# A change to a kernel

A Trainium2 kernel in Tile for eight cores. Each change is traced through the code before it is run; then its result is given, and at the end why.

## The inputs

From the reference program:

~~~python
kernel_name = 'mk_xattn_seq_d2_seqx_r4_f9a3ee'
~~~

The reference program's inputs, by name, type and shape, before any split over the cores:

~~~text
x: bfloat16 [128, 128, 256]
ctx_1024: bfloat16 [128, 128, 256]
mask_1x1xSxS2_fk1: bfloat16 [1, 1, 128, 128]
mask_Bx1x1xS2_fk0: bfloat16 [128, 1, 1, 128]
L0_xattn_mask: bfloat16 [256, 256]
L0_xattn_wq: bfloat16 [128, 16, 3]
L0_xattn_wk: bfloat16 [128, 16, 3]
L0_xattn_wv: bfloat16 [128, 16, 3]
L0_xattn_gamma: bfloat16 [128]
L0_xattn_beta: bfloat16 [128]
L1_xattn_mha1_wq: bfloat16 [256, 256]
L1_xattn_mha1_bq: bfloat16 [256]
L1_xattn_mha1_wk: bfloat16 [256, 256]
L1_xattn_mha1_bk: bfloat16 [256]
L1_xattn_mha1_wv: bfloat16 [256, 256]
L1_xattn_mha1_bv: bfloat16 [256]
L1_xattn_mha1_wo: bfloat16 [256, 256]
L1_xattn_mha1_bo: bfloat16 [256]
L1_xattn_mha2_wq: bfloat16 [256, 256]
L1_xattn_mha2_bq: bfloat16 [256]
L1_xattn_mha2_wk: bfloat16 [256, 256]
L1_xattn_mha2_bk: bfloat16 [256]
L1_xattn_mha2_wv: bfloat16 [256, 256]
L1_xattn_mha2_bv: bfloat16 [256]
L1_xattn_mha2_wo: bfloat16 [256, 256]
L1_xattn_mha2_bo: bfloat16 [256]
L1_xattn_ffn_w1: bfloat16 [256, 1024]
L1_xattn_ffn_b1: bfloat16 [1024]
L1_xattn_ffn_w2: bfloat16 [1024, 256]
L1_xattn_ffn_b2: bfloat16 [256]
L1_xattn_ln1_g: bfloat16 [256]
L1_xattn_ln1_b: bfloat16 [256]
L1_xattn_ln2_g: bfloat16 [256]
L1_xattn_ln2_b: bfloat16 [256]
L1_xattn_ln3_g: bfloat16 [256]
L1_xattn_ln3_b: bfloat16 [256]
~~~

## The kernel

This version passes the check below.

~~~python
from concourse import bass, mybir
from concourse.masks import make_identity
F32 = mybir.dt.float32
BF = mybir.dt.bfloat16
ACT = mybir.ActivationFunctionType
ALU = mybir.AluOpType
AX = mybir.AxisListType
NU = 8
LAG = 7
SHIFT2 = 30.0
SUM_LO, SUM_HI = 1e-30, 1e30
def input_shard_spec():
    ax = ("core_a", "core_b", "hbm")
    return {
        "x": (ax, None, None),
        "ctx_1024": (ax, None, None),
        "mask_Bx1x1xS2_fk0": (ax, None, None, None),
    }
class NS:
    pass
def bc(ap, n):
    return ap.unsqueeze(1).to_broadcast([128, n, ap.shape[1]])
def load_unit(tc, P, u, ins):
    nc = tc.nc
    ts = []
    for n, src in (("xp", "x"), ("cp", "ctx_1024")):
        t = P.io.tile([128, 2, 258], BF, name=n)
        nc.sync.dma_start(out=t[:, :, 1:257], in_=ins[src][bass.ds(2 * u, 2), :, :].rearrange("b c l -> c b l"))
        nc.gpsimd.tensor_copy(t[:, :, 0:258:257], t[:, :, 2:256:253])
        ts.append(t)
    return ts
def setup_a(tc, ins, P):
    nc = tc.nc
    W = NS()
    W.safe = False
    c = P.const
    W.ident = c.tile([128, 128], BF, name="ident")
    make_identity(nc, W.ident[:])
    wc = {}
    for n in ("wq", "wk", "wv"):
        wc[n] = c.tile([128, 16, 3], BF, name="w_c" + n)
        nc.scalar.dma_start(out=wc[n][:], in_=ins["L0_xattn_" + n][:, :, :])
    W.io0 = load_unit(tc, P, 0, ins)
    m0 = c.tile([128, 2, 256], BF, name="w_m0")
    nc.scalar.dma_start(out=m0[:], in_=ins["L0_xattn_mask"][:, :].rearrange("(t p) k -> p t k", p=128))
    W.g0 = c.tile([128, 128], BF, name="w_g0")
    nc.scalar.dma_start(out=W.g0[:], in_=ins["L0_xattn_gamma"][:].unsqueeze(0).to_broadcast([128, 128]))
    W.b0 = c.tile([128, 128], BF, name="w_b0")
    nc.scalar.dma_start(out=W.b0[:], in_=ins["L0_xattn_beta"][:].unsqueeze(0).to_broadcast([128, 128]))
    m8 = c.tile([128, 8], F32, name="m8")
    nc.gpsimd.memset(m8[:], 1.0)
    nc.gpsimd.affine_select(out=m8[:], in_=m8[:], pattern=[[-16, 8]], compare_op=ALU.is_ge, fill=0.0, base=0, channel_multiplier=1)
    nc.gpsimd.affine_select(out=m8[:], in_=m8[:], pattern=[[16, 8]], compare_op=ALU.is_ge, fill=0.0, base=15, channel_multiplier=-1)
    meo = c.tile([128, 2], F32, name="meo")
    nc.vector.tensor_reduce(out=meo[:], in_=m8[:].rearrange("p (g e) -> p e g", e=2), axis=AX.X, op=ALU.add)
    W.me, W.mo = meo[:, 0:1], meo[:, 1:2]
    for n in ("wq", "wk", "wv"):
        wt = c.tile([128, 3, 128], BF, name="ct" + n)
        ps = P.ps.tile([128, 3, 128], BF, name="ps_w", tag="a")
        for t in range(3):
            ex = P.tmp.tile([128, 8, 16], BF, name="ex")
            nc.vector.tensor_tensor(out=ex[:], in0=bc(wc[n][:, :, t], 8), in1=m8[:].unsqueeze(2).to_broadcast([128, 8, 16]), op=ALU.mult)
            nc.tensor.transpose(ps[:, t, :], ex[:].rearrange("p g i -> p (g i)"), W.ident[:])
        nc.vector.tensor_copy(wt[:], ps[:])
        setattr(W, "c" + n, wt)
    e0 = c.tile([128, 2, 256], BF, name="e0")
    nc.scalar.activation(e0[:], m0[:], ACT.Exp, scale=-1e9)
    W.ok = c.tile([128, 8], F32, name="okc")
    junk = P.tmp.tile([128, 128], BF, name="junk")
    nc.vector.tensor_scalar(junk[:], e0[:, 0, 128:256], 0.0, 0.0, op0=ALU.is_equal, op1=ALU.add, accum_out=W.ok[:, 0:1])
    nc.vector.tensor_scalar(junk[:], e0[:, 1, 0:128], 1.0, 0.0, op0=ALU.is_equal, op1=ALU.add, accum_out=W.ok[:, 1:2])
    ps = P.ps.tile([128, 2, 128], BF, name="ps_m", tag="a")
    for t in range(2):
        nc.tensor.transpose(ps[:, t, :], e0[:, t, t * 128:(t + 1) * 128], W.ident[:])
    W.e0d = c.tile([128, 2, 128], BF, name="e0d")
    nc.vector.tensor_copy(W.e0d[:], ps[:])
    W.eps = {}
    for e in (1e-5, 1e-6):
        W.eps[e] = c.tile([128, 1], F32, name="eps%d" % len(W.eps))
        nc.vector.memset(W.eps[e][:], e)
    W.va0 = [c.tile([128, 4, 8, 17], BF, name="va0_%d" % i) for i in range(3)]
    W.va1 = [c.tile([128, 2, 16, 17], BF, name="va1_%d" % i) for i in range(3)]
    W.va2 = [c.tile([128, 2, 16, 17], BF, name="va2_%d" % i) for i in range(3)]
    for v in W.va0 + W.va1 + W.va2:
        nc.gpsimd.memset(v[:], 1.0)
    return W
def setup_b(tc, ins, P, W):
    nc = tc.nc
    c = P.const
    def load(name, shape, ap, eng):
        t = c.tile(shape, BF, name="w_" + name)
        eng.dma_start(out=t[:], in_=ap)
        return t
    for k in ("mha1", "mha2"):
        for n in ("wk", "wq", "wv", "wo"):
            setattr(W, k + n, load(k + n, [128, 2, 256], ins["L1_xattn_%s_%s" % (k, n)][:, :].rearrange("(t p) f -> p t f", p=128), nc.scalar if k == "mha1" else nc.sync))
    rows = c.tile([28, 128], BF, name="vrows")
    names = ["mha1_bq", "mha1_bk", "mha1_bv", "mha2_bq", "mha2_bk", "mha2_bv", "ln1_g", "ln1_b", "ln2_g", "ln2_b"]
    r = 0
    W.col = {}
    for i, n in enumerate(names):
        nc.gpsimd.dma_start(out=rows[r:r + 2, :], in_=ins["L1_xattn_" + n][:].rearrange("(t p) -> t p", p=128))
        W.col[n] = r
        r += 2
    nc.gpsimd.dma_start(out=rows[r:r + 8, :], in_=ins["L1_xattn_ffn_b1"][:].rearrange("(t p) -> t p", p=128))
    W.col["ffn_b1"] = r
    m2 = load("m2", [16, 128], ins["mask_Bx1x1xS2_fk0"][:, 0, 0, :], nc.gpsimd)
    mb = load("mb", [128, 128], ins["mask_1x1xSxS2_fk1"][0, 0, 0:1, :].to_broadcast([128, 128]), nc.gpsimd)
    brow = c.tile([1, 3, 256], BF, name="brow")
    for i, n in enumerate(("mha1_bo", "mha2_bo", "ffn_b2")):
        nc.gpsimd.dma_start(out=brow[:, i, :], in_=ins["L1_xattn_" + n][:].unsqueeze(0))
    W.w1 = load("w1", [128, 2, 1024], ins["L1_xattn_ffn_w1"][:, :].rearrange("(t p) f -> p t f", p=128), nc.sync)
    W.w2 = load("w2", [128, 8, 256], ins["L1_xattn_ffn_w2"][:, :].rearrange("(t p) f -> p t f", p=128), nc.sync)
    W.g3 = load("g3", [128, 256], ins["L1_xattn_ln3_g"][:].unsqueeze(0).to_broadcast([128, 256]), nc.gpsimd)
    W.b3 = load("b3", [128, 256], ins["L1_xattn_ln3_b"][:].unsqueeze(0).to_broadcast([128, 256]), nc.gpsimd)
    ps = P.ps.tile([128, 28], BF, name="ps_v", tag="a")
    nc.tensor.transpose(ps[:], rows[:], W.ident[0:28, 0:28])
    W.cols = c.tile([128, 28], F32, name="cols")
    nc.vector.tensor_copy(W.cols[:], ps[:])
    colsb = c.tile([128, 28], BF, name="colsb")
    nc.vector.tensor_copy(colsb[:], W.cols[:])
    W.ones2 = c.tile([128, 128], BF, name="ones2")
    nc.vector.memset(W.ones2[:], 0.0)
    nc.vector.memset(W.ones2[0:1, :], 1.0)
    W.brows = c.tile([128, 3, 256], BF, name="brows")
    nc.vector.memset(W.brows[:], 0.0)
    for i, k in enumerate(("mha1", "mha2")):
        ps = P.ps.tile([1, 256], F32, name="ps_b", tag="a")
        cv = W.col[k + "_bv"]
        for t in range(2):
            nc.tensor.matmul(ps[:], colsb[:, cv + t:cv + t + 1], getattr(W, k + "wo")[:, t, :], start=(t == 0), stop=(t == 1))
        nc.vector.tensor_tensor(out=W.brows[0:1, i, :], in0=ps[:], in1=brow[:, i, :], op=ALU.add)
    nc.vector.tensor_copy(W.brows[0:1, 2, :], brow[:, 2, :])
    ps = P.ps.tile([128, 16], BF, name="ps_m2", tag="a")
    nc.tensor.transpose(ps[:], m2[:], W.ident[0:16, 0:16])
    W.m2c = c.tile([128, 16], F32, name="m2c")
    nc.vector.tensor_scalar(W.m2c[:], ps[:], -1e9, -SHIFT2, op0=ALU.mult, op1=ALU.add)
    mf = load("mf", [128, 128], ins["mask_1x1xSxS2_fk1"][0, 0, :, :], nc.gpsimd)
    junk = P.tmp.tile([128, 128], BF, name="junk")
    nc.vector.scalar_tensor_tensor(junk[:], mf[:], 1.0, mb[:], op0=ALU.mult, op1=ALU.is_equal, accum_out=W.ok[:, 2:3])
    W.mb = mb
    pieces = (-3992977408.0, -7012352.0, -10240.0)
    assert sum(pieces) == -4e9
    pid3 = c.tile([128, 4], F32, name="pid3")
    nc.gpsimd.iota(pid3[:], pattern=[[-32, 4]], base=0, channel_multiplier=1, allow_small_or_imprecise_dtypes=True)
    sel = c.tile([128, 3, 4], F32, name="sel")
    for i in range(3):
        nc.vector.tensor_scalar(sel[:, i, :], pid3[:], float(i), pieces[i], op0=ALU.is_equal, op1=ALU.mult)
    val = c.tile([128, 1], F32, name="val")
    nc.vector.tensor_reduce(out=val[:], in_=sel[:], axis=AX.XY, op=ALU.add)
    W.crow = c.tile([128, 512], BF, name="crow")
    nc.vector.memset(W.crow[:], 1.0)
    nc.vector.tensor_scalar(W.crow[:], W.crow[:], val[:], None, op0=ALU.mult)
    mm = c.tile([128, 1], F32, name="mm")
    nc.vector.tensor_reduce(out=mm[:], in_=mb[:], axis=AX.X, op=ALU.min)
    W.mmb = c.tile([128, 1], F32, name="mmb")
    nc.vector.tensor_scalar(W.mmb[:], mm[:], 1e9, None, op0=ALU.mult)
def rstd_of(nc, P, W, mv, n, eps):
    ln = P.st.tile([128, 4], F32, name="ln")
    nc.scalar.activation(ln[:, 0:n], mv[:, 0:n, 1], ACT.Ln, bias=W.eps[eps][:])
    rs = P.st.tile([128, 4], F32, name="rs")
    nc.scalar.activation(rs[:, 0:n], ln[:, 0:n], ACT.Exp, scale=-0.5)
    return rs
def masked_pair(nc, P, W, qf, shape, tag):
    qe = P.w.tile(shape, BF, name="qe" + tag)
    qo = P.w.tile(shape, BF, name="qo" + tag)
    nc.vector.tensor_scalar(qe[:], qf[:], W.me, None, op0=ALU.mult)
    nc.gpsimd.tensor_scalar(qo[:], qf[:], W.mo, 1.0, op0=ALU.mult, op1=ALU.mult)
    return qe, qo
def rc_of(P, W, u, o):
    if W.safe:
        return P.st.tile([128, 16], F32, name="src")[:]
    return P.rc[:, 96 * u + o:96 * u + o + 16]
def layer0(tc, P, W, u, ins):
    nc = tc.nc
    xp, cp = W.io0 if u is P.u0 else load_unit(tc, P, u, ins)
    psq = P.ps.tile([128, 2, 256], F32, name="psq", tag="a")
    for t in range(3):
        nc.tensor.matmul(psq[:], W.cwq[:, t, :], xp[:, :, t:t + 256], start=(t == 0), stop=(t == 2))
    qf = P.w.tile([128, 2, 256], BF, name="qf0")
    nc.scalar.copy(qf[:], psq[:])
    qe, qo = masked_pair(nc, P, W, qf, [128, 2, 256], "0")
    yield
    psk = P.ps.tile([128, 2, 256], F32, name="psk", tag="a")
    for t in range(3):
        nc.tensor.matmul(psk[:], W.cwk[:, t, :], cp[:, :, t:t + 256], start=(t == 0), stop=(t == 2))
    kf = P.w.tile([128, 2, 256], BF, name="kf0")
    nc.vector.tensor_copy(kf[:], psk[:])
    yield
    psv = P.ps.tile([128, 4, 128], F32, name="psv", tag="a")
    for b in range(2):
        for kt in range(2):
            for t in range(3):
                nc.tensor.matmul(psv[:, b * 2 + kt, :], cp[:, b, kt * 128 + t:kt * 128 + t + 128], W.cwv[:, t, :], start=(t == 0), stop=(t == 2))
    va = W.va0[0 if W.safe else u % 3]
    nc.scalar.copy(va[:, :, :, 0:16], psv[:].rearrange("p k (h d) -> p k h d", d=16))
    yield
    pt0, pt1 = {}, {}
    sc = float(8.0 ** -0.5)
    def scores0(b, half):
        s = P.ps2.tile([128, 2, 512], F32, name="s2", tag="s")
        for e, q in ((0, qe), (1, qo)):
            for gi in range(2):
                r = 32 * (2 * half + gi)
                nc.tensor.matmul(s[:, gi, e * 256:(e + 1) * 256], kf[r:r + 32, b, 0:128], q[r:r + 32, b, :], start=True, stop=True)
        p = P.pt.tile([128, 4, 256], BF, name="pt0")
        nc.scalar.activation(p[:].rearrange("p (g e) q -> p g (e q)", g=2), s[:], ACT.Exp, scale=sc)
        nc.gpsimd.tensor_tensor(out=p[:, :, 0:128], in0=p[:, :, 0:128], in1=bc(W.e0d[:, 0, :], 4), op=ALU.mult)
        pt0[b, half] = p
    def scores1(half):
        s = P.ps2.tile([128, 2, 512], F32, name="s2", tag="s")
        for b in range(2):
            for e, q in ((0, qe), (1, qo)):
                for gi in range(2):
                    r = 32 * (2 * half + gi)
                    o = (b * 2 + e) * 128
                    nc.tensor.matmul(s[:, gi, o:o + 128], kf[r:r + 32, b, 128:256], q[r:r + 32, b, 128:256], start=True, stop=True)
        p = P.pt.tile([128, 8, 128], BF, name="pt1")
        nc.scalar.activation(p[:].rearrange("p (g e) q -> p g (e q)", g=2), s[:], ACT.Exp, scale=sc)
        nc.gpsimd.tensor_tensor(out=p[:], in0=p[:], in1=bc(W.e0d[:, 1, :], 8), op=ALU.mult)
        pt1[half] = p
    for args in () if W.safe else ((0,), (1,), (0, 0), (0, 1), (1, 0), (1, 1)):
        (scores1 if len(args) == 1 else scores0)(*args)
        yield
    psc = P.ps.tile([128, 4, 128], BF, name="psc", tag="a")
    for b in range(2):
        for t in range(2):
            nc.tensor.transpose(psc[:, b * 2 + t, :], cp[:, b, 1 + t * 128:129 + t * 128], W.ident[:])
    cT = P.l.tile([128, 4, 128], BF, name="cT")
    nc.vector.tensor_copy(cT[:], psc[:])
    yield
    xr = P.w.tile([128, 4, 128], F32, name="xr")
    mv = P.st.tile([128, 4, 2], F32, name="mv")
    bs = P.st.tile([128, 4, 6], F32, name="bs")
    for b in range(2):
        po = P.ps.tile([128, 16, 17], F32, name="po", tag="a")
        for qt in range(2):
            for h in range(8):
                if W.safe:
                    r, q = 32 * (h // 2), (qe, qo)[h % 2]
                    pT = safe_head(nc, P, W, q[r:r + 32, b, qt * 128:(qt + 1) * 128], kf[r:r + 32, b, :], W.M0[:, qt, :], sc)
                    for kt in range(2):
                        nc.tensor.matmul(po[:, qt * 8 + h, :], pT[:, kt, :], va[:, b * 2 + kt, h, :], start=(kt == 0), stop=(kt == 1))
                    continue
                half, ge = h // 4, h % 4
                nc.tensor.matmul(po[:, qt * 8 + h, :], pt0[b, half][:, ge, qt * 128:(qt + 1) * 128], va[:, b * 2, h, :], start=True, stop=(qt == 0))
                if qt == 1:
                    nc.tensor.matmul(po[:, qt * 8 + h, :], pt1[half][:, (ge // 2) * 4 + b * 2 + ge % 2, :], va[:, b * 2 + 1, h, :], start=False, stop=True)
        psx = P.ps.tile([128, 2, 128], BF, name="psx", tag="a")
        for qt in range(2):
            nc.tensor.transpose(psx[:, qt, :], xp[:, b, 1 + qt * 128:129 + qt * 128], W.ident[:])
        rc = rc_of(P, W, u, 16 * b)
        nc.vector.reciprocal(rc, po[:, :, 16])
        on = P.w.tile([128, 16, 16], F32, name="on0")
        nc.vector.tensor_tensor(out=on[:], in0=po[:, :, 0:16], in1=rc.unsqueeze(2).to_broadcast([128, 16, 16]), op=ALU.mult)
        nc.vector.tensor_tensor(out=xr[:, 2 * b:2 * b + 2, :], in0=psx[:], in1=on[:].rearrange("p (t h) d -> p t (h d)", t=2), op=ALU.add)
        yield
        for qt in range(2):
            nc.vector.bn_stats(out=bs[:, 2 * b + qt, :], in_=xr[:, 2 * b + qt, :])
        for qt in range(2):
            nc.vector.bn_aggr(out=mv[:, 2 * b + qt, :], in_=bs[:, 2 * b + qt, :])
    yield
    rs = rstd_of(nc, P, W, mv, 4, 1e-5)
    yield
    z = P.w.tile([128, 4, 128], BF, name="z0")
    for i in range(4):
        nc.vector.tensor_scalar(z[:, i, :], xr[:, i, :], mv[:, i, 0:1], rs[:, i:i + 1], op0=ALU.subtract, op1=ALU.mult)
    x1 = P.l.tile([128, 4, 128], BF, name="x1")
    nc.vector.tensor_tensor(out=x1[:], in0=z[:], in1=bc(W.g0[:], 4), op=ALU.mult)
    nc.vector.tensor_tensor(out=x1[:], in0=x1[:], in1=bc(W.b0[:], 4), op=ALU.add)
    return x1, cT
def mha(tc, P, W, u, k, xq, xkv):
    nc = tc.nc
    first = k == "mha1"
    wq, wk, wv, wo = (getattr(W, k + n) for n in ("wq", "wk", "wv", "wo"))
    xq4 = xq[:].rearrange("p (b t) c -> p b t c", b=2)
    xk4 = xkv[:].rearrange("p (b t) c -> p b t c", b=2)
    def proj(w, x4, bias, name):
        ps = P.ps.tile([128, 2, 2, 128], F32, name="psp", tag="a")
        for t in range(2):
            for dt in range(2):
                nc.tensor.matmul(ps[:, t, :, :], w[:, dt, t * 128:(t + 1) * 128], x4[:, :, dt, :], start=(dt == 0), stop=(dt == 1))
        o = P.w.tile([128, 2, 2, 128], BF, name=name)
        cb = W.col[k + bias]
        nc.vector.tensor_tensor(out=o[:].rearrange("p t b c -> p t (b c)"), in0=ps[:].rearrange("p t b c -> p t (b c)"),
                                in1=W.cols[:, cb:cb + 2].unsqueeze(2).to_broadcast([128, 2, 256]), op=ALU.add)
        return o
    qf = proj(wq, xq4, "_bq", "qf" + k)
    yield
    kf = proj(wk, xk4, "_bk", "kf" + k)
    qe, qo = masked_pair(nc, P, W, qf, [128, 2, 2, 128], k)
    yield
    psv = P.ps.tile([128, 2, 256], F32, name="psv1", tag="a")
    for b in range(2):
        for dt in range(2):
            nc.tensor.matmul(psv[:, b, :], xk4[:, b, dt, :], wv[:, dt, :], start=(dt == 0), stop=(dt == 1))
    if first:
        va = W.va1[0 if W.safe else u % 3]
        nc.scalar.copy(va[:, :, :, 0:16], psv[:].rearrange("p b (h d) -> p b h d", d=16))
    else:
        va = W.va2[0 if W.safe else u % 3]
        nc.scalar.copy(va[:, :, :, 0:16], psv[:].rearrange("p b (h d) -> p b h d", d=16))
    yield
    ats = []
    for b in range(2):
        pts = []
        for half in () if W.safe else range(2):
            s = P.ps2.tile([128, 2, 512], F32, name="s2", tag="s")
            if first:
                for gi in range(2):
                    r = 32 * (2 * half + gi)
                    nc.tensor.matmul(s[:, gi, :], W.mb[r:r + 3, :], W.crow[r:r + 3, :], start=True, stop=False)
            for t in range(2):
                for e, q in ((0, qe), (1, qo)):
                    for gi in range(2):
                        r = 32 * (2 * half + gi)
                        o = (t * 2 + e) * 128
                        nc.tensor.matmul(s[:, gi, o:o + 128], kf[r:r + 32, t, b, :], q[r:r + 32, t, b, :], start=not first, stop=(not first or (t == 1 and e == 1)))
            p = P.pt.tile([128, 2, 4, 128], BF, name="ptm")
            bias = W.mmb[:] if first else W.m2c[:, 2 * u + b:2 * u + b + 1]
            nc.scalar.activation(p[:].rearrange("p g e q -> p g (e q)"), s[:], ACT.Exp, scale=0.25, bias=bias)
            pts.append(p)
            yield
        po = P.ps.tile([128, 16, 17], F32, name="po1", tag="a")
        for h in range(16):
            t, g, e = h // 8, (h % 8) // 2, h % 2
            if W.safe:
                r, q = 32 * g, (qe, qo)[e]
                pT = safe_head(nc, P, W, q[r:r + 32, t, b, :], kf[r:r + 32, t, b, :], (W.M1 if first else W.M2[b])[:], 0.25)
                nc.tensor.matmul(po[:, h, :], pT[:, 0, :], va[:, b, h, :], start=True, stop=True)
                continue
            nc.tensor.matmul(po[:, h, :], pts[g // 2][:, g % 2, t * 2 + e, :], va[:, b, h, :], start=True, stop=True)
        rc = rc_of(P, W, u, (32 if first else 64) + 16 * b)
        nc.vector.reciprocal(rc, po[:, :, 16])
        at = P.w.tile([128, 16, 16], BF, name="at" + k)
        nc.vector.tensor_tensor(out=at[:], in0=po[:, :, 0:16], in1=rc.unsqueeze(2).to_broadcast([128, 16, 16]), op=ALU.mult)
        ats.append(at)
    yield
    psT = P.ps.tile([128, 4, 128], BF, name="psT", tag="a")
    for b in range(2):
        for t in range(2):
            nc.tensor.transpose(psT[:, b * 2 + t, :], ats[b][:, 8 * t:8 * t + 8, :].rearrange("p h d -> p (h d)"), W.ident[:])
    aT = P.w.tile([128, 4, 128], BF, name="aT" + k)
    nc.vector.tensor_copy(aT[:], psT[:])
    yield
    psy = P.ps.tile([128, 2, 256], F32, name="psy", tag="a")
    for b in range(2):
        nc.tensor.matmul(psy[:, b, :], W.ones2[:], W.brows[:, 0 if first else 1, :], start=True, stop=False)
        for t in range(2):
            nc.tensor.matmul(psy[:, b, t * 128:(t + 1) * 128], xq[:, b * 2 + t, :], W.ident[:], start=False, stop=False)
        for t in range(2):
            nc.tensor.matmul(psy[:, b, :], aT[:, b * 2 + t, :], wo[:, t, :], start=False, stop=(t == 1))
    z = yield from norm(tc, P, W, psy, "1" if first else "2")
    yield
    name = "ln1" if first else "ln2"
    psz = P.ps.tile([128, 2, 2, 128], BF, name="psz", tag="a")
    for b in range(2):
        for t in range(2):
            nc.tensor.transpose(psz[:, b, t, :], z[:, b, t * 128:(t + 1) * 128], W.ident[:])
    o = P.l.tile([128, 4, 128], BF, name="o" + name)
    o4 = o[:].rearrange("p (b t) c -> p b t c", b=2)
    cg, cb = W.col[name + "_g"], W.col[name + "_b"]
    for t in range(2):
        nc.vector.tensor_scalar(o4[:, :, t, :], psz[:, :, t, :], W.cols[:, cg + t:cg + t + 1], W.cols[:, cb + t:cb + t + 1], op0=ALU.mult, op1=ALU.add)
    return o
def norm(tc, P, W, psy, tag):
    nc = tc.nc
    ys = P.w.tile([128, 2, 256], F32, name="ys")
    nc.scalar.copy(ys[:], psy[:])
    yield
    bs = P.st.tile([128, 4, 6], F32, name="bs")
    mv = P.st.tile([128, 4, 2], F32, name="mv")
    for b in range(2):
        nc.vector.bn_stats(out=bs[:, b, :], in_=ys[:, b, :])
    for b in range(2):
        nc.vector.bn_aggr(out=mv[:, b, :], in_=bs[:, b, :])
    yield
    rs = rstd_of(nc, P, W, mv, 2, 1e-6)
    yield
    z = P.w.tile([128, 2, 256], BF, name="z" + tag)
    for b in range(2):
        nc.vector.tensor_scalar(z[:, b, :], ys[:, b, :], mv[:, b, 0:1], rs[:, b:b + 1], op0=ALU.subtract, op1=ALU.mult)
    return z
def ffn(tc, P, W, u, x2):
    nc = tc.nc
    x4 = x2[:].rearrange("p (b t) c -> p b t c", b=2)
    hT = P.w.tile([128, 8, 2, 128], BF, name="hT")
    cb = W.col["ffn_b1"]
    for mp in range(4):
        ps = P.ps.tile([128, 2, 2, 128], F32, name="psh", tag="a")
        for i in range(2):
            m = 2 * mp + i
            for dt in range(2):
                nc.tensor.matmul(ps[:, i, :, :], W.w1[:, dt, m * 128:(m + 1) * 128], x4[:, :, dt, :], start=(dt == 0), stop=(dt == 1))
        for i in range(2):
            m = 2 * mp + i
            if mp % 2 == 0:
                nc.scalar.activation(hT[:, m, :, :], ps[:, i, :, :], ACT.Relu, bias=W.cols[:, cb + m:cb + m + 1])
            else:
                nc.vector.tensor_scalar(hT[:, m, :, :], ps[:, i, :, :], W.cols[:, cb + m:cb + m + 1], 0.0, op0=ALU.add, op1=ALU.max)
        yield
    psy = P.ps.tile([128, 2, 256], F32, name="psy", tag="a")
    for b in range(2):
        nc.tensor.matmul(psy[:, b, :], W.ones2[:], W.brows[:, 2, :], start=True, stop=False)
        for t in range(2):
            nc.tensor.matmul(psy[:, b, t * 128:(t + 1) * 128], x2[:, b * 2 + t, :], W.ident[:], start=False, stop=False)
        for m in range(8):
            nc.tensor.matmul(psy[:, b, :], hT[:, m, b, :], W.w2[:, m, :], start=False, stop=(m == 7))
    z = yield from norm(tc, P, W, psy, "3")
    yield
    o = P.w.tile([128, 2, 256], BF, name="ofin")
    nc.gpsimd.tensor_tensor(out=o[:], in0=z[:], in1=bc(W.g3[:], 2), op=ALU.mult)
    nc.gpsimd.tensor_tensor(out=o[:], in0=o[:], in1=bc(W.b3[:], 2), op=ALU.add)
    return o
def send(tc, P, u, o, out):
    nc = tc.nc
    every = P.ev.tile([128, 8, 2, 256], BF, name="every")
    with tc.collective(replica_groups=[list(range(8))], shared_outs=[every[:]], sems=1) as cc:
        (recv,) = cc.sems
        inc = cc.remote_dma_broadcast_einops(every[:].rearrange("p r b l -> p r (b l)"), o.rearrange("p b l -> p (b l)"), remote_sem=recv, repeat="R p f -> S p R f")
        cc.wait_inc(recv, inc, acquire=[every[:]])
    dst = out[:, :, :].rearrange("(r n) c l -> n c r l", r=8)
    for b in range(2):
        nc.sync.dma_start(out=dst[2 * u + b], in_=every[:, :, b, :])
def verdict(tc, P, W):
    nc = tc.nc
    n = 96 * NU
    junk = P.tmp.tile([128, n], F32, name="junkr")
    nc.vector.tensor_scalar(junk[:], P.rc[:], 1.0 / SUM_HI, 0.0, op0=ALU.is_ge, op1=ALU.add, accum_out=W.ok[:, 3:4])
    nc.vector.tensor_scalar(junk[:], P.rc[:], 1.0 / SUM_LO, 0.0, op0=ALU.is_le, op1=ALU.add, accum_out=W.ok[:, 4:5])
    tot = P.st.tile([128, 1], F32, name="tot")
    nc.vector.tensor_reduce(out=tot[:], in_=W.ok[:, 0:5], axis=AX.X, op=ALU.add)
    good = P.const.tile([128, 2], BF, name="good")
    nc.vector.tensor_scalar(good[:], tot[:].to_broadcast([128, 2]), float(2 * n + 3 * 128), None, op0=ALU.is_equal)
    goods = P.const.tile([128, 8, 2], BF, name="goods")
    with tc.collective(replica_groups=[list(range(8))], shared_outs=[goods[:]], sems=1) as cc:
        (recv,) = cc.sems
        inc = cc.remote_dma_broadcast_einops(goods[:], good[:], remote_sem=recv, repeat="R p f -> S p R f")
        cc.wait_inc(recv, inc, acquire=[goods[:]])
    ones = P.const.tile([128, 1], BF, name="onec")
    nc.vector.memset(ones[:], 1.0)
    ps = P.ps.tile([1, 8], F32, name="ps_g", tag="a")
    nc.tensor.matmul(ps[:], ones[:], goods[:, :, 0], start=True, stop=True)
    sm = P.st.tile([1, 1], F32, name="sm")
    nc.vector.tensor_reduce(out=sm[:], in_=ps[:], axis=AX.X, op=ALU.add)
    cnt = P.const.tile([1, 1], mybir.dt.int32, name="cnt")
    nc.vector.tensor_copy(cnt[:], sm[:])
    return cnt
def safe_head(nc, P, W, q, k, mask, scale):
    n = k.shape[1]
    s = P.ps.tile([128, n], F32, name="ss", tag="s")
    nc.tensor.matmul(s[:], q, k, start=True, stop=True)
    lg = P.w.tile([128, n], F32, name="lg")
    nc.vector.scalar_tensor_tensor(lg[:], s[:], scale, mask, op0=ALU.mult, op1=ALU.add)
    mx = P.st.tile([128, 1], F32, name="mx")
    nc.vector.tensor_reduce(out=mx[:], in_=lg[:], axis=AX.X, op=ALU.max)
    nc.vector.tensor_scalar(lg[:], lg[:], mx[:], None, op0=ALU.subtract)
    p = P.w.tile([128, n], BF, name="sp")
    nc.scalar.activation(p[:], lg[:], ACT.Exp)
    pT = P.ps.tile([128, n // 128, 128], BF, name="spT", tag="t")
    for t in range(n // 128):
        nc.tensor.transpose(pT[:, t, :], p[:, t * 128:(t + 1) * 128], W.ident[:])
    o = P.w.tile([128, n // 128, 128], BF, name="pTs")
    nc.vector.tensor_copy(o[:], pT[:])
    return o
def safe_pass(tc, P, W, ins, out):
    nc = tc.nc
    W.safe = True
    W.M0 = P.const.tile([128, 2, 256], F32, name="M0")
    W.M1 = P.const.tile([128, 128], F32, name="M1")
    t0 = P.w.tile([128, 2, 256], BF, name="t0")
    nc.sync.dma_start(out=t0[:], in_=ins["L0_xattn_mask"][:, :].rearrange("(t p) k -> p t k", p=128))
    nc.vector.tensor_scalar(W.M0[:], t0[:], -1e9, None, op0=ALU.mult)
    t1 = P.w.tile([128, 128], BF, name="t1")
    nc.sync.dma_start(out=t1[:], in_=ins["mask_1x1xSxS2_fk1"][0, 0, :, :])
    nc.vector.tensor_scalar(W.M1[:], t1[:], -1e9, None, op0=ALU.mult)
    res = P.const.tile([128, 2 * NU, 256], BF, name="res")
    with tc.For_i(0, NU, 1) as i:
        W.M2 = []
        for b in range(2):
            t2 = P.w.tile([128, 128], BF, name="t2")
            nc.sync.dma_start(out=t2[:], in_=ins["mask_Bx1x1xS2_fk0"][bass.ds(2 * i + b, 1), 0, 0, :].to_broadcast([128, 128]))
            m = P.w.tile([128, 128], F32, name="M2")
            nc.vector.tensor_scalar(m[:], t2[:], -1e9, None, op0=ALU.mult)
            W.M2.append(m)
        g = body(tc, P, W, i, ins)
        try:
            while True:
                next(g)
        except StopIteration as e:
            nc.vector.tensor_copy(res[:, bass.ds(2 * i, 2), :], e.value[:])
    for u in range(NU):
        send(tc, P, u, res[:, 2 * u:2 * u + 2, :], out)
def unit(tc, P, W, u, ins, out):
    o = yield from body(tc, P, W, u, ins)
    if u == NU - 1:
        P.cnt = verdict(tc, P, W)
    yield
    send(tc, P, u, o[:], out)
def body(tc, P, W, u, ins):
    x1, cT = yield from layer0(tc, P, W, u, ins)
    yield
    o1 = yield from mha(tc, P, W, u, "mha1", x1, x1)
    yield
    o2 = yield from mha(tc, P, W, u, "mha2", o1, cT)
    yield
    return (yield from ffn(tc, P, W, u, o2))
def run(gens, lag, at_step):
    live, step = [], 0
    gens = list(gens)
    while gens or live:
        if step in at_step:
            at_step[step]()
        if gens and step % lag == 0:
            live.append(gens.pop(0))
        for g in list(live):
            try:
                next(g)
            except StopIteration:
                live.remove(g)
        step += 1
def kernel(tc, ins, outs):
    nc = tc.nc
    P = NS()
    with tc.sbuf_pool(name="const", bufs=1) as P.const:
        with (
            tc.sbuf_pool(name="tmp", bufs=2) as P.tmp,
            tc.sbuf_pool(name="io", bufs=4) as P.io,
            tc.sbuf_pool(name="w", bufs=2) as P.w,
            tc.sbuf_pool(name="l", bufs=4) as P.l,
            tc.sbuf_pool(name="st", bufs=12) as P.st,
            tc.sbuf_pool(name="pt", bufs=6) as P.pt,
            tc.sbuf_pool(name="ev", bufs=3) as P.ev,
            tc.psum_pool(name="ps", bufs=4) as P.ps,
            tc.psum_pool(name="ps2", bufs=2) as P.ps2,
        ):
            P.rc = P.const.tile([128, 96 * NU], F32, name="rcs")
            nc.scalar.preload_act_table_set("natural_log_exp_and_others")
            P.u0 = 0
            W = setup_a(tc, ins, P)
            gens = [unit(tc, P, W, u, ins, outs[0]) for u in range(NU)]
            run(gens, LAG, {4: lambda: setup_b(tc, ins, P, W)})
        good = nc.values_load(P.cnt[:], min_val=0, max_val=1024)
        with tc.If(good < 1024):
            with (
                tc.sbuf_pool(name="s_const", bufs=1) as P.const,
                tc.sbuf_pool(name="s_io", bufs=1) as P.io,
                tc.sbuf_pool(name="s_w", bufs=1) as P.w,
                tc.sbuf_pool(name="s_l", bufs=2) as P.l,
                tc.sbuf_pool(name="s_st", bufs=4) as P.st,
                tc.sbuf_pool(name="s_ev", bufs=2) as P.ev,
                tc.psum_pool(name="s_ps", bufs=2) as P.ps,
            ):
                P.u0 = None
                safe_pass(tc, P, W, ins, outs[0])
~~~

## The check

Each version is built for the chip and then run in the instruction-level simulator with its race detector on. The run must end, and the outputs must be finite and agree with the reference within bounds. A version can fail by a data race, a semaphore race, a deadlock, NaN or inf, wrong values, a read of memory that it has not written, or a refusal by the build. The simulator fills memory that was never written with NaN and refuses most reads of bytes that still belong to an earlier tile. Tile gives a tile its slot at its first write; tiles of one tag take their slots in the order in which the code first writes them, while other ready work may be reordered; a deadlock over slots is found when the kernel is built.

## Change 1, to the kernel above

~~~diff
--- before.py
+++ after.py
@@ -6,7 +6,7 @@
 ALU = mybir.AluOpType
 AX = mybir.AxisListType
 NU = 8
-LAG = 7
+LAG = 4
 SHIFT2 = 30.0
 SUM_LO, SUM_HI = 1e-30, 1e30
 def input_shard_spec():
~~~

### Trace

1. The diff has one hunk: `LAG = 7` becomes `LAG = 4`. In `run`, `step % lag == 0` now starts unit u at step 4u, so more units are interleaved. No shape, pool, tag, `bufs` or instruction changes. What changes is program order among units, which matters for the hand-rotated `va0/va1/va2` (index `u % 3`), for the pools' slots, and for `setup_b` at step 4.

2. The position of each piece in a unit is counted by yields. Layer 0: qf 0, kf 1, `va0` write 2, scores1 3–4, scores0 5–8, cT 9, po 10 and 11, statistics to 12, rstd 13, x1 14. mha1: qf 15, kf 16, va1 17, scores 18–21, po1 at 20 and 22, aT 23, psy/ys 24, z 27, psz/o 28. mha2 is the same plus 14: kf 30, va2 31, po1 34 and 36, ys 38, z 41, o 42. ffn: 43–46, ys 47, z 50, ofin 51. Send is 52.

3. Are the `va` buffers overwritten too early in program order? Tile would honour that order, so it would give wrong values. Unit 3 writes `va0[0]` at step 12+2=14; unit 0 reads it last at 11. For va1, unit 3 writes at 29 and unit 0 reads last at 22. For va2, 43 against 36. The last reuse, unit 7 after unit 4, has the same gaps. `va = W.va0[0 if W.safe else u % 3]` remains sound. Column 16 of ones is never rewritten.

4. Is `setup_b` traced before its names are used? `at_step[step]()` runs at step 4, before that step's units. The first user is unit 0's `W.mha1wq` at 15. Unit 1 starts at step 4 and needs only `setup_a` names. Verdict is at 28+51=79, after every other unit's rc writes.

5. Tags with `bufs=2` in `w`: qe0/qo0 live 0–8, and unit 2 writes them at step 8; the live list advances unit 0 first, so its last read precedes. kf0 lives 1–8 against 9. mha qe/kf live 16–21 against 24. The two `at` tiles are read at 23, and the next unit's first comes at 24. hT lives 43–47 against 51. xr lives 10–14 against 18.

6. `pt`, six slots: pt0 comes at 5,6,7,8, then 9,10,11,12. The seventh, at 11, needs `pt0[0,0]`, read at 10; the ninth, at 13, needs `pt0[1,0]`, read at 11. pt1 of unit 3 at 15 follows reads ending at 11. ptm has two streams of about two live tiles each. `io`: xp is read until 11, and unit 4 loads at 16.

7. `l`, four slots: x1 lives 14–24 against 30, oln1 28–38 against 44. cT lives from 9 to 31 (mha2's `proj(wk, xk4...)` and psv1), while unit 4 writes its cT at 16+9=25. The fifth cT is therefore written in program order before unit 0's last reads. At lag 7 this was 37.

8. Does that close a cycle? `nc.vector.tensor_copy(cT[:], psc[:])` of unit 4 must defer, and psc keeps one of the four "a" banks. Unit 5's psc at 29 takes a second. Unit 0's psp at 30 and psv1 at 31 then need one bank at a time, and two remain. psc of unit 6 comes at 33, after 31. When unit 0's reads end, cT of unit 4 is written and its psc is freed, so at most two wait. The widest need in between, po plus psx, is two consecutive tiles and fits. Units 5, 6 and 7 repeat this with units 1, 2 and 3.

9. Could psy hold further banks behind `ys` (two slots)? Lives are 24–27, 38–41 and 47–50, so three overlap. An older ys is freed by bn_stats, rstd and z, none of which needs a new "a" bank, so psy clears by itself. Lag 7 also overlapped three: writes at 45, 45 and 47, with the first two live until 48, and the scalar copy preceding the needed rstd in program order. That shows deferral of a blocked first write already occurring; ready work passes it.

10. Score banks "s" free when exp gets a pt slot; po, which frees pt, needs neither s nor cT. Sends remain in unit order on every core, and `every` has three slots with the same per-unit use. PSUM stays at 4+4 banks; no accumulation group changes.

11. No fault found. The riskiest access is the fifth cT write, closed by two "a" banks remaining for unit 0's kf and psv1 projections. The residual risk is a slot deadlock at build. The forecast is a pass.

Verdict before the run: it passes the check (chance of passing: 85 in 100).

### Result

The version passed the check.

## Why change 1 passed

A near version deadlocked:

~~~text
concourse.bass_interp.DeadlockException: Deadlock detected!
Tile cT_1378 (needed by I-1379, InstTensorCopy from kernel.py::230) is waiting for a slot of tag 'cT' (without tag= or offset=, a tile's tag is its name) of pool 'l' (bufs=4); all of that tag's slots are held by cT_1096, cT_506, cT_680, cT_873.
Tile psv1_2294 (needed by I-2295, InstMatmult from kernel.py::296) is waiting for a slot of tag 'a' of pool 'ps' (bufs=4); all of that tag's slots are held by psc_1373, psc_1695, psc_1994, psc_2287.
[cut]
~~~

From that version to this one:

~~~diff
--- before.py
+++ after.py
@@ -7,5 +7,5 @@
 AX = mybir.AxisListType
 NU = 8
-LAG = 3
+LAG = 4
 SHIFT2 = 30.0
 SUM_LO, SUM_HI = 1e-30, 1e30
~~~

The weakest place is the `cT` tag of pool `l` (bufs=4). A unit writes its `cT` at its own step 9. It reads it last at step 31, where `mha2` forms `psv1` through `xk4[:, b, dt, :]`. The fifth `cT`, unit 4's, therefore waits for unit 0. While `nc.vector.tensor_copy(cT[:], psc[:])` waits, `psc` keeps one of the four `a` banks that unit 0 needs to reach that read.

With `LAG = 3`, units 4 to 7 write `psc` at steps 21, 24, 27 and 30, all before unit 0's `psv1` at 31. The message shows this: `cT_1378` waits on four held `cT` slots, and `psv1_2294` waits on `psc_1373`, `psc_1695`, `psc_1994` and `psc_2287`. The message prints tile names and no unit numbers; the units follow from the steps just given, and the count matches exactly.

With `LAG = 4` those writes fall at 25, 29, 33 and 37. Only two `psc` tiles can be waiting before step 31, and two banks remain for unit 0's `kf` and `psv1`. Unit 0 then releases its `cT` and unit 4's copy proceeds. Later, units 5 and 6 wait together on units 1 and 2, still two at most.

The deciding rule is slot allocation in first-write order, stated with the check and shown by the message. A build deadlock gives no program, so the near version never reaches a chip.

The trace in hindsight. The forecast was right. Steps 7 and 8 decided it: the fifth `cT` at 25 against a last read at 31, with two `psc` tiles waiting and two banks left. The near run's four `psc` holders confirm that mechanism.

Step 10 is false where it says "po, which frees pt, needs neither s nor cT". In `mha2` the tile that frees `ptm` is `po1`. It reads `va`, filled from `psv1`, whose operand `xk4` is `cT`. This adds a dependence on the same `cT` release and does not alter the bank count.

The pass settles step 11's "slot deadlock at build" for this version, and agrees with step 9's answer about `ys`.

To carry over. When a change starts units closer together, compare each rotating tile's last read with the write that reuses its slot; where that write comes earlier, count how many blocked copies hold PSUM slots before the releasing read, and check that enough remain for the work leading to it.
